# A change to a kernel

A Trainium2 kernel in raw Bass. Each change is traced through the code before it is run; then its result is given, and at the end why.

## The inputs

From the reference program:

~~~python
kernel_name = 'mk_flamingo_gated_d1_seqx_r4_e6a9f2'
~~~

The reference program's inputs, by name, type and shape:

~~~text
x: float32 [4, 512, 256]
ctx_1024: float32 [4, 1024, 256]
g_xattn: float32 [1]
g_ffn: float32 [1]
L0_xattn_cos: float32 [1024, 32]
L0_xattn_sin: float32 [1024, 32]
L0_xattn_ln_lat_g: float32 [256]
L0_xattn_ln_lat_b: float32 [256]
L0_xattn_ln_ctx_g: float32 [256]
L0_xattn_ln_ctx_b: float32 [256]
L0_xattn_Wq: float32 [256, 1024]
L0_xattn_Wkv: float32 [256, 2048]
L0_xattn_Wo: float32 [1024, 256]
L0_xattn_bo: float32 [256]
L0_ffn_w1: float32 [4, 256, 1024]
L0_ffn_b1: float32 [4, 1024]
L0_ffn_w2: float32 [4, 1024, 256]
L0_ffn_b2: float32 [4, 256]
L0_ffn_wr: float32 [256, 4]
L0_ffn_br: float32 [4]
~~~

## The kernel

This version passes the check below. Parts that the changes do not touch are left out, as marked.

~~~python
from contextlib import ExitStack
import concourse.bass as bass
from concourse import mybir
ALU = mybir.AluOpType
ACT = mybir.ActivationFunctionType
F32 = mybir.dt.float32
F32R = mybir.dt.float32r
EPS = 1e-5
CLIP = 11.0
EXP_LOW, EXP_HIGH = 1.6701700790245659e-05, 59874.14171519782
def flamingo_kernel(nc, x, ctx_in, g_xattn, g_ffn, cos, sin, lat_g, lat_b, ctx_g, ctx_b, w_q, w_kv, w_o, b_o,
                    w_1, b_1, w_2, b_2, w_r, b_r, out):
    P = 128
    B, N, D = x.shape
    S = ctx_in.shape[1]
    INNER = w_q.shape[1]
    HALF = cos.shape[1]
    DH = 2 * HALF
    E, _, HID = w_1.shape
    KT = D // P
    UNITS = INNER // (4 * DH)
    UW = 4 * DH
    ST = S // P
    NT = N // P
# ... lines 25 to 28 left out
    MT = HID // P
    EARLY = (B - 1) * NT
    TS = 256
    TOKENS = B * N
    JOBS = (2 * TOKENS) // TS + E - 1
    FULL = (2 * EARLY * P) // TS - E + 1
    OPEN = FULL + E
# ... lines 36 to 41 stand in the diff
            return stack.enter_context(nc.sbuf_tensor(name, [P] + shape, dt))
        def ps(name, width):
            return stack.enter_context(nc.psum_tensor(name, [P, width], F32))
        def sem(name):
            return stack.enter_context(nc.semaphore(name))
        w2all = sb("w2all", [E * 2 * MT * D], F32R)
# ... lines 48 to 51 left out
        lat_t = acts[:, 4 * S:4 * S + 4 * N].rearrange("p (l k n) -> p l k n", l=2, k=KT)
        o_sp = acts[:, 4 * S + 4 * N:].rearrange("p (l q n) -> p l q n", l=2, q=2)
        x_k = acts[:, 4 * S:4 * S + 4 * N].rearrange("p (t l k n) -> p t l k n", t=2, l=2, k=KT)
        q_hid = sb("q_hid", [8 * N], F32R)
        q_sp = q_hid[:, 0:4 * N].rearrange("p (r l n) -> p r l n", r=2, l=2)
        hid_sp = q_hid[:, 0:4 * N].rearrange("p (r l n) -> p r l n", r=4, l=2)
# ... lines 58 to 62 left out
        pall = prob[:].rearrange("p a h n -> p (a h n)")
        wkv_raw = pall.rearrange("p (u k w n) -> p u k w n", u=4, k=KT, w=2)
        acc = sb("acc", [2, 2 * N])
        xacc = sb("xacc", [B * NT, D])
# ... lines 67 to 70 left out
        rows = sb("rows", [4, REC])
        more = sb("more", [4, REC])
# ... lines 73 to 94 left out
        sel = sb("sel", [4, 2, 2])
        target = sb("target", [4, 2], mybir.dt.int32)
        r_keep = sb("r_keep", [48])
# ... lines 98 to 131 left out
        f_neg = f_stats[:, 40:40 + 2 * NT]
        f_mv = f_stats[:, 96:128].rearrange("p (t c) -> p t c", c=2)
        f_rs = f_stats[:, 128:160].rearrange("p (a t) -> p a t", a=2)
# ... lines 135 to 140 stand in the diff
        temp = lat_r[:].rearrange("p t d -> p (t d)")
        blank = temp[:, 760:760 + REC]
        r_counts = temp[:, 0:96]
# ... lines 144 to 165 left out
        y_all = [lat_r[:], acc[:, 0, :].rearrange("p (t d) -> p t d", t=NT), more[:, :, 0:D]]
# ... lines 167 to 170 left out
        mi = ps("mi", N)
        hb = [kv[:], sc[0][:, 0:N], sc[0][:, N:2 * N], pv[:]]
        yb = [sc[1][:, 0:N], sc[1][:, N:2 * N]]
        xs_d = nc.dram_tensor("slots_x", [JOBS * TS, REC], F32)
        ys_d = nc.dram_tensor("tokens_y", [2 * TOKENS, D], F32)
# ... lines 176 to 186 left out
        const2 = sem("const2")
# ... lines 188 to 239 left out
        slots_clear = sem("slots_clear")
# ... lines 241 to 249 left out
        s_tr = sem("s_tr")
        s_high = sem("s_high")
        s_ready = sem("s_ready")
# ... lines 253 to 259 stand in the diff
        cs_out = sem("cs_out")
        y_took = sem("y_took")
        z_took = sem("z_took")
        ld_b2 = sem("ld_b2")
        ld_c = [sem("ld_c0"), sem("ld_c1")]
# ... lines 265 to 270 stand in the diff
        f_ldw = [sem("f_ldw0"), sem("f_ldw1")]
        f_stat = sem("f_stat")
        f_agg = sem("f_agg")
# ... lines 274 to 287 left out
        w_low = sem("w_low")
# ... lines 289 to 294 left out
        h_mm = sem("h_mm")
# ... lines 296 to 299 left out
        y_mm = sem("y_mm")
        fin = sem("fin")
# ... lines 302 to 310 left out
        QH = N // 2
# ... lines 312 to 315 left out
        def wait(eng, semaphore, count):
            if count > 0:
                eng.wait_ge(semaphore, count)
# ... lines 319 to 335 left out
        def piece_raw(piece):
            i = RAW_OF[piece]
            spare = more[:].rearrange("p t d -> p (t d)")[:, 0:1024]
# ... lines 339 to 341 left out
        def piece_of(piece, part):
            if piece < KT:
                return w1_of(0, piece, part)
            at = (piece - KT) * 2048 + part * 1024
# ... lines 346 to 351 stand in the diff
            if part == 0:
                return q_hid[:, 4 * N + k * 1024:4 * N + (k + 1) * 1024]
            return (wq[:].rearrange("p l k n -> p (l k n)"), acts[:, 4 * S + 4 * N:4 * S + 4 * N + 1024])[k]
        def w2_of(e, m, part):
            return w2all[:, bass.ds(e * 4096 + (m // 4 * 2 + part) * 1024 + m % 4 * D, D)]
# ... lines 357 to 368 left out
        def raw_of(job, k):
            if job == 1:
                return wraw[:, k * 1024:(k + 1) * 1024]
            at = (job % 2 * KT + k) * 1024
# ... lines 373 to 395 left out
        def _(sp):
# ... lines 397 to 407 left out
            def load_wo(b, u, last):
# ... lines 409 to 412 left out
                for g in range(4):
                    half, h = g // 2, g % 2
                    at = h * DH + half * 32
                    sp.dma_start(w_raw[g * 32:(g + 1) * 32], w_o[u * UW:(u + 1) * UW, :].rearrange("(q p) n -> p q n", p=P)
                                 [at:at + 32]).then_inc(ld_wo, 16)
# ... lines 418 to 421 left out
            def before():
# ... lines 423 to 429 left out
                sp.dma_start(xacc[:, 0:NT, :], x[0].rearrange("(a p) d -> p a d", p=P)).then_inc(ld_x[0], 16)
# ... lines 431 to 443 left out
                for t in range(1, B):
                    sp.dma_start(xacc[:, t * NT:(t + 1) * NT, :], x[t].rearrange("(a p) d -> p a d", p=P)).then_inc(ld_x[1], 16)
            def step(b, u, s, last):
# ... lines 447 to 454 left out
                    load_ctx(b + 1, i - LOAD)
                if last and i == STEPS:
# ... lines 457 to 462 stand in the diff
                if last and u == UNITS - 1:
                    for piece in LOADS_AT[s]:
                        load_piece(piece, expert[0])
# ... lines 466 to 469 left out
            expert = [None]
            def load_piece(piece, e):
# ... lines 472 to 485 left out
                else:
                    src = w_2[(piece - KT) // 2].rearrange("(h m p) n -> h p m n", h=2, p=P)[(piece - KT) % 2]
                    sp.dma_start(piece_raw(piece).rearrange("p (m n) -> p m n", n=D), src).then_inc(ld_p[i], 16)
            def load_slots(k):
# ... lines 490 to 494 left out
                wait(sp, s_tr, k - 1)
                wait(sp, chosen, k - 1)
                sp.dma_start(x_slots[:, k % 2], xs_d[k * TS:(k + 1) * TS, :].rearrange("(i p) d -> p i d", p=P)
                             ).then_inc(ld_slot[k % 2], 16)
            def load_weights(job):
# ... lines 500 to 506 left out
                else:
                    sp.wait_ge(w_low, job - 2)
                    if job - 2 in SHARED:
                        sp.wait_ge(shared_low, SHARED.index(job - 2) + 1)
                at = job % 2 * KT * 1024
# ... lines 512 to 514 left out
            def load_constant(n):
                if n == 0:
                    sp.wait_ge(p_low, PIECES)
                wait(sp, c_took, 2 * (n - 1))
# ... lines 519 to 521 left out
            def load_tokens(n):
                b, r = n // 2, n % 2
                if n == 0:
                    sp.wait_ge(cs_mm, 1)
                    sp.wait_ge(y_done[0], 32 * ((DONE + 1) // 2))
                    sp.wait_ge(y_done[1], 32 * (DONE // 2))
# ... lines 528 to 539 stand in the diff
            sp.dma_start(b2_rows, b_2[:]).then_inc(ld_b2, 16)
            load_constant(0)
            load_constant(1)
# ... lines 543 to 547 left out
                if 6 <= k < 13:
                    load_constant(2 * (k - 5))
                    load_constant(2 * (k - 5) + 1)
# ... lines 551 to 562 stand in the diff
        def _(pool):
            g = nc.gpsimd
            def ctx_scale(b, t):
# ... lines 566 to 569 left out
            def lat_scale(b):
# ... lines 571 to 574 left out
                def chain(ins):
                    n[0] = n[0] + 1
                    ins.then_inc(l_ch, 1)
                    pool.wait_ge(l_ch, n[0])
# ... lines 579 to 584 left out
                g.tensor_tensor(e1, e2, r, ALU.mult).then_inc(l_scale, 1)
            def wq_low(b, u):
                pool.wait_ge(wq_high, b * UNITS + u + 1)
                g.tensor_tensor(wq[:, 1], w_raw[:], wq[:, 0].bitcast(F32), ALU.subtract).then_inc(wq_ready, 1)
            def wo_low(b, u):
                pool.wait_ge(wo_high, b * UNITS + u + 1)
                g.tensor_tensor(wo[:, 1], w_raw[:], wo[:, 0].bitcast(F32), ALU.subtract).then_inc(wo_ready, 1)
            def rotate(b, u, t):
# ... lines 593 to 595 left out
                wait(pool, rot, n)
                g.tensor_tensor(rot_s[:].rearrange("p (h a c) -> p h a c", h=4, a=2), kh[:, :, ::-1, :],
                                sinb[:, t].unsqueeze(1).to_broadcast([P, 4, 2, HALF]), ALU.mult).then_inc(rot2, 1)
# ... lines 599 to 606 left out
            def rows_scale(lo, hi):
                pool.wait_ge(f_kept, hi // NT)
                n = hi - lo
                g.tensor_tensor(f_rs[:, 0, lo:hi], f_mv[:, lo:hi, 1], eps[:, 0:1].to_broadcast([P, n]), ALU.add).then_inc(f_eps, 1)
                pool.wait_ge(f_eps, 1 if lo == 0 else 2)
                g.tensor_tensor(f_rs[:, 1, lo:hi], f_rs[:, 0, lo:hi], mhalf[:, 0:1].to_broadcast([P, n]),
                                ALU.pow).then_inc(f_rstd, 1)
                if lo == 0:
                    pool.wait_ge(f_rstd, 1)
                    g.tensor_tensor(f_neg, f_mv[:, 0:hi, 0], f_rs[:, 1, 0:hi], ALU.mult).then_inc(neg_mean, 1)
                    pool.wait_ge(neg_mean, 1)
                    g.tensor_scalar(f_neg, f_neg, -1.0, None, ALU.mult).then_inc(neg_mean, 1)
            def scatter(n):
# ... lines 620 to 626 stand in the diff
                    pool.wait_ge(rows_out, NT)
                if n == 16:
                    pool.wait_ge(rec_out, 3)
# ... lines 630 to 633 left out
            def scatter_late(n):
                j, r = EARLY + n // 2, n % 2
                if n == 0:
                    pool.wait_ge(r_routed, 2)
                    pool.wait_ge(rec_out, 4)
                g.indirect_dma_start(xs_d[:], bass.IndirectOffsetOnAxis(ap=route[:, r, j:j + 1], axis=0),
                                     scatter_row(j), None,
# ... lines 641 to 646 stand in the diff
                                         bounds_check=2 * TOKENS - 1, oob_is_err=False).then_inc(y_done[k % 2], 16)
            def w1_low(job, chunk):
                k, cols = chunk // 2, slice(chunk % 2 * 512, (chunk % 2 + 1) * 512)
# ... lines 650 to 654 left out
                low = g.tensor_tensor(w1_of(job, k, 1)[:, cols], raw_of(job, k)[:, cols],
                                      w1_of(job, k, 0)[:, cols].bitcast(F32), ALU.subtract)
                if chunk == (2 if job in SHARED else 3):
                    low.then_inc(w_low, 1)
            def before():
# ... lines 660 to 663 left out
                g.memset(more[:], 0.0).then_inc(f_norm, NT)
# ... lines 665 to 667 left out
                g.affine_select(out=ident[:], in_=ident[:], compare_op=ALU.not_equal, fill=1.0, base=0,
                                pattern=[[-1, P]], channel_multiplier=1).then_inc(const, 1)
                g.affine_select(out=tri[:], in_=ones[:], compare_op=ALU.is_gt, fill=0.0, base=0,
                                pattern=[[1, P]], channel_multiplier=-1).then_inc(const2, 1)
                g.iota(index[:], pattern=[[1, 24]], base=0, channel_multiplier=0,
                       allow_small_or_imprecise_dtypes=True).then_inc(const2, 1)
                g.iota(spans[:], pattern=[[TS, 6]], base=TS, channel_multiplier=0,
                       allow_small_or_imprecise_dtypes=True).then_inc(const2, 1)
                g.iota(token[:], pattern=[[P, B * NT]], base=-FAR, channel_multiplier=1,
                       allow_small_or_imprecise_dtypes=True).then_inc(const2, 1)
                g.iota(below[:], pattern=[[1, E + 1], [-1, E]], base=0, channel_multiplier=0,
                       allow_small_or_imprecise_dtypes=True).then_inc(const2, 1)
                pool.wait_ge(const2, 5)
                g.tensor_scalar(below[:], below[:], 0.0, None, ALU.is_gt).then_inc(const2, 1)
# ... lines 682 to 692 left out
            def step(b, u, s, last):
# ... lines 694 to 712 left out
                if last and i == STEPS:
                    pool.wait_ge(l_tr, 2 * B)
                    g.memset(blank, 0.0).then_inc(zeroed, 1)
# ... lines 716 to 718 left out
            for job in range(1, JOBS):
                for chunk in range(3 if job in SHARED else 4):
                    w1_low(job, chunk)
                for n in range(*LATE_SCATTERS.get(job, (0, 0))):
                    scatter_late(n)
                if job == 2:
# ... lines 725 to 732 stand in the diff
            def bcast(v):
                return v.rearrange("(a n) -> a n", a=1).to_broadcast([P, v.shape[0]])
            def k_split(b, u, t):
                act.wait_ge(k_tr, kv_no(b, u, t) + 1)
                a.activation(k_part(u, t, 0), tr[:, 0:UW].rearrange("p (j s) -> p j s", j=2), ACT.Copy).then_inc(k_out, 1)
            def kv_evac(b, u, t):
                act.wait_ge(kv_ready, kv_no(b, u, t) + 1)
                wait(act, rot2, kv_no(b, u, t))
                bank = kv_bank(b, u, t)
                a.activation(k_raw[:], bank[:, 0:UW], ACT.Copy).then_inc(kraw_out, 1)
                a.activation(val[:, u % 2, t, :], bank[:, UW:2 * UW], ACT.Copy).then_inc(kv_out, 1)
            def ctx_affine(b, t, bank, high=True):
                act.wait_ge(c_tr, tile_no(b, t) + 1)
                wait(act, c_ready, tile_no(b, t))
                for dst in ((ctx_t[:, 0, :, t * P:(t + 1) * P], c_aff) if high else (c_aff,)):
                    for k in range(KT):
                        last = a.activation(dst[:, k, :], bank[:, k * P:(k + 1) * P], ACT.Identity,
                                            scale=affine[:, 2, k:k + 1], bias=affine[:, 3, k:k + 1])
                last.then_inc(c_affd, 1)
            def lat_affine(b, hf, bank):
                act.wait_ge(l_tr, b * 2 + hf + 1)
                wait(act, l_ready, b * 2 + hf)
                if hf == 0 and b:
                    act.wait_ge(f_lmm, 2 * b + 1)
                for dst in (lat_t[:, 0, :, hf * QH:(hf + 1) * QH], l_aff):
                    for k in range(KT):
                        last = a.activation(dst[:, k, :], bank[:, k * QH:(k + 1) * QH], ACT.Identity,
                                            scale=affine[:, 0, k:k + 1], bias=affine[:, 1, k:k + 1])
                last.then_inc(l_affd, 1)
            def o_round(b, p):
                act.wait_ge(o_norm, pair_no(b, p) + 1)
                a.activation(o_sp[:, 0, p % 2, :], recip[:], ACT.Copy).then_inc(o_high, 1)
# ... lines 765 to 770 left out
            def wq_round(b, u):
                act.wait_ge(ld_wq, (b * UNITS + u + 1) * 16)
                a.activation(wq[:, 0], w_raw[:], ACT.Copy).then_inc(wq_high, 1)
            def wo_round(b, u):
                act.wait_ge(ld_wo, (b * UNITS + u + 1) * 64)
                a.activation(wo[:, 0], w_raw[:], ACT.Copy).then_inc(wo_high, 1)
            def q_round(b, p):
                act.wait_ge(q_mm, pair_no(b, p) + 1)
                a.activation(q_sp[:, p % 2, 0, :], mi[:], ACT.Copy).then_inc(q_high, 1)
# ... lines 780 to 834 left out
            def step(b, u, s, last):
# ... lines 836 to 863 left out
                if last and i == R_RANK + 1:
                    act.wait_ge(f_diff, 1)
                    a.activation(f_tmp[:, 0:EARLY, :], f_logit[:, 0:EARLY, :], ACT.Exp).then_inc(f_exp, 1)
# ... lines 867 to 877 left out
            def gelu(n):
                job, m = n // MT, n % MT
                act.wait_ge(h_mm, n + 1)
                h = hidden_bank(n)[:, 0:TS]
                a.activation(h, h, ACT.Gelu, bias=b1k[:, n:n + 1]).then_inc(h_act, 1)
                if m in ACT_HIGHS:
                    act.wait_ge(h_act, n + 1)
                    wait(act, y_mm, n - 3)
                    a.activation(hid_sp[:, n % 4, 0, 0:TS], h, ACT.Identity, bias=ngbk[:, n:n + 1]).then_inc(h_higha, 1)
            def bias_gelu(lo, hi, part):
# ... lines 888 to 890 left out
                a.activation(ngbk[:, lo:hi], gbk[:, lo:hi], ACT.Copy, scale=-1.0).then_inc(ngbk_done, 1)
# ... lines 892 to 894 left out
            for n in range(JOBS * MT):
# ... lines 896 to 907 left out
                if job == LATE_RANK and m == 0:
                    x_out(B, 0, tr[:], 0)
                    x_out(B, 1, mi[:], 1)
                if job == LATE_RANK + 1 and m == 6:
                    act.wait_ge(f_diff, 2)
# ... lines 913 to 926 stand in the diff
            v = nc.vector
            def ctx_stats(b, t):
                dve.wait_ge(ld_ctx[t % 4], b * (16 * ST // 4) + 16 * (t // 4 + 1))
                v.bn_stats(c_bn[:, t % 4, :], rows[:, t % 4, 0:D]).then_inc(c_st, 1)
            def ctx_aggregate(b, t):
                v.bn_aggr(c_mv[:, t % 4, :], c_bn[:, t % 4, :]).then_inc(c_ag, 1)
            def ctx_norm(b, t):
                dve.wait_ge(c_rstd, tile_no(b, t) + 1)
                v.tensor_scalar(rows[:, t % 4, 0:D], rows[:, t % 4, 0:D], c_mv[:, t % 4, 0:1], c_rs[:, t % 4, 1:2],
                                ALU.subtract, ALU.mult).then_inc(c_norm, 1)
            def ctx_low(b, t):
                dve.wait_ge(c_affd, tile_no(b, t) + 1)
                v.tensor_tensor(ctx_t[:, 1, :, t * P:(t + 1) * P], c_aff[:], ctx_t[:, 0, :, t * P:(t + 1) * P].bitcast(F32),
                                ALU.subtract).then_inc(c_ready, 1)
            def ctx_split(t):
# ... lines 942 to 944 left out
                v.tensor_tensor(ctx_t[:, 1, :, t * P:(t + 1) * P], c_aff[:], ctx_t[:, 0, :, t * P:(t + 1) * P].bitcast(F32),
                                ALU.subtract).then_inc(c_ready, 1)
            def k_low(b, u, t):
                dve.wait_ge(k_out, kv_no(b, u, t) + 1)
                v.tensor_tensor(k_part(u, t, 1), tr[:, 0:UW].rearrange("p (j s) -> p j s", j=2),
                                k_part(u, t, 0).bitcast(F32), ALU.subtract).then_inc(k_ready, 1)
            def lat_stats(b, t):
                first = b == 0
                dve.wait_ge(ld_x[0 if first else 1], 16 if first else 16 * (B - 1))
                row = xacc[:, b * NT + t, :]
                v.bn_stats(l_bn[:, t, :], row).then_inc(l_st, 1)
            def lat_aggregate(b, t):
                v.bn_aggr(l_mv[:, t, :], l_bn[:, t, :]).then_inc(l_ag, 1)
            def lat_norm(b, t):
                dve.wait_ge(l_scale, b + 1)
                row = xacc[:, b * NT + t, :]
                v.tensor_scalar(lat_r[:, t, :], row, l_mv[:, t, 0:1], l_rs[:, 0, t:t + 1],
                                ALU.subtract, ALU.mult).then_inc(l_norm, 1)
            def lat_low(b, hf):
                dve.wait_ge(l_affd, b * 2 + hf + 1)
                sl = slice(hf * QH, (hf + 1) * QH)
                v.tensor_tensor(lat_t[:, 1, :, sl], l_aff[:], lat_t[:, 0, :, sl].bitcast(F32),
                                ALU.subtract).then_inc(l_ready, 1)
# ... lines 968 to 1019 left out
            def residual(b, u, hf, bank=mi):
                dve.wait_ge(wo_mm, (b * UNITS + u) * 2 + hf + 1)
                dst = xacc[:, b * NT + 2 * hf:b * NT + 2 * hf + 2, :]
# ... lines 1023 to 1161 left out
            def rows_bias(j, first):
                if first == 0:
                    dve.wait_ge(ld_bo, 16)
                row = row_at(xacc, j)
# ... lines 1166 to 1170 left out
            def rows_keep(b):
                dve.wait_ge(f_agg, b * NT + NT)
                dst = f_mv[:, b * NT:(b + 1) * NT, :]
# ... lines 1174 to 1186 left out
            def logits(b, hf):
                dve.wait_ge(f_lmm, 2 * b + hf + 2)
                at = b * NT + 2 * hf
# ... lines 1190 to 1196 left out
            def chain(ins):
                n_chain[0] += 1
                ins.then_inc(f_chain, 1)
                dve.wait_ge(f_chain, n_chain[0])
# ... lines 1201 to 1255 left out
            def route_slots():
# ... lines 1257 to 1264 left out
                v.tensor_copy(route[:, :, 0:EARLY], r_slot[:, :, 0:EARLY]).then_inc(r_routed, 1)
# ... lines 1266 to 1276 left out
            def tile_biases(lo, hi):
                K = hi - lo
                held = r_owner[:, lo:hi]
                v.tensor_tensor(mine[:, lo:hi, :], held.unsqueeze(2).to_broadcast([P, K, E]),
                                index[:, 0:E].unsqueeze(1).to_broadcast([P, K, E]), ALU.is_equal).then_inc(mine_out, 1)
                b1e = b1t[:].rearrange("p (e m) -> p e m", e=E)
                for e in range(E):
                    ins = v.scalar_tensor_tensor(r_bias[:, e, 0:K], held.unsqueeze(2).to_broadcast([P, K, MT]), float(e),
                                                 b1e[:, e].unsqueeze(1).to_broadcast([P, K, MT]), ALU.is_equal, ALU.mult)
                chain(ins)
                v.tensor_reduce(b1k[:, lo * MT:hi * MT].rearrange("p (k m) -> p k m", m=MT),
# ... lines 1288 to 1294 stand in the diff
                chain(v.tensor_copy(r_counts[:, 0:2 * NT * E], mi[:, 2 * P:2 * P + 2 * NT * E]))
                totals = r_counts[:, NT * E:2 * NT * E].rearrange("p (t e) -> p e t", e=E)
                chain(v.tensor_reduce(r_num, totals, mybir.AxisListType.X, ALU.add))
                chain(v.tensor_tensor(r_num, r_num, r_rem, ALU.add))
                chain(v.tensor_tensor(r_over[:, :, 0:2], r_num.unsqueeze(2).to_broadcast([P, E, 2]),
                                      spans[:, 0:2].unsqueeze(1).to_broadcast([P, E, 2]), ALU.is_gt))
                chain(v.tensor_reduce(r_tiles, r_over[:, :, 0:2], mybir.AxisListType.X, ALU.add))
                chain(v.tensor_tensor(r_prod[:, 0:E], below[:, 0:E], r_tiles.unsqueeze(1).to_broadcast([P, E, E]), ALU.mult))
# ... lines 1303 to 1308 left out
            def late_places():
                place = r_counts[:, 0:NT * E].rearrange("p (t e) -> p t e", e=E)
                at, fit = r_pos[:, 0:NT], r_fit[:, 0:NT]
# ... lines 1312 to 1318 left out
            def late_slots():
                places(r_pos[:, 0:NT], f_rank[:, EARLY:, :], NT)
                v.tensor_copy(route[:, :, EARLY:], r_slot[:, :, 0:NT]).then_inc(r_routed, 1)
# ... lines 1322 to 1328 left out
            def piece_low(piece):
                dve.wait_ge(p_high, piece + 1)
                v.tensor_tensor(piece_of(piece, 1), piece_raw(piece), piece_of(piece, 0).bitcast(F32),
                                ALU.subtract).then_inc(p_low, 1)
            def slots_low(k):
                dve.wait_ge(s_high, k + 1)
                v.tensor_tensor(x_k[:, k % 2, 1], slot_bank(k)[:].rearrange("p (k n) -> p k n", k=KT), x_k[:, k % 2, 0].bitcast(F32),
                                ALU.subtract).then_inc(s_ready, 1)
# ... lines 1337 to 1349 left out
            def constant(n):
# ... lines 1351 to 1355 left out
                for i in range(2):
                    src, c = w2_st[:, n % 2, i], gb[:, e * MT + 2 * q + i:e * MT + 2 * q + i + 1]
                    if n == i == 0:
                        v.tensor_scalar(c_part, src, c, None, ALU.mult).then_inc(c_took, 1)
                    else:
                        dve.wait_ge(c_took, 2 * n + i)
                        v.scalar_tensor_tensor(c_part, src, c, c_part, ALU.mult, ALU.add).then_inc(c_took, 1)
            def constant_sum():
                dve.wait_ge(cs_mm, 1)
                v.tensor_scalar(csum, mi[:, 0:D], fgate, None, ALU.mult).then_inc(cs_out, 1)
                dve.wait_ge(cs_out, 1)
            def finish(t):
                dst = xacc[:, t * NT:(t + 1) * NT, :]
                v.tensor_tensor(dst, dst, csum.unsqueeze(1).to_broadcast([P, NT, D]), ALU.add).then_inc(fin, 1)
            def hidden(n):
                dve.wait_ge(h_act, n + 1)
                wait(dve, y_mm, n - 3)
                m = n % MT
                src, dst, c = hidden_bank(n)[:, 0:TS], hid_sp[:, n % 4], gbk[:, n:n + 1]
                if m in ACT_HIGHS:
                    dve.wait_ge(h_higha, n // MT * len(ACT_HIGHS) + ACT_HIGHS.index(m) + 1)
                else:
                    v.tensor_scalar(dst[:, 0, 0:TS], src, c, None, ALU.subtract).then_inc(h_high, 1)
                    own = [q for q in range(MT) if q not in ACT_HIGHS]
                    dve.wait_ge(h_high, n // MT * len(own) + own.index(m) + 1)
                v.scalar_tensor_tensor(dst[:, 1, 0:TS], src, c, dst[:, 0, 0:TS].bitcast(F32),
                                       ALU.subtract, ALU.subtract).then_inc(h_ready, 1)
            def shared_part(job):
                dve.wait_ge(w_high, job * 4)
                v.tensor_tensor(w1_of(job, 1, 1)[:, 512:1024], raw_of(job, 1)[:, 512:1024],
                                w1_of(job, 1, 0)[:, 512:1024].bitcast(F32), ALU.subtract).then_inc(shared_low, 1)
            def copy_slots(k):
                dve.wait_ge(y_mm, (k + 1) * MT)
                wait(dve, y_done[k % 2], 32 * (k // 2))
                for i in range(2):
                    last = v.tensor_scalar(y_st[:, k % 2, i], yb[k % 2][:, i * D:(i + 1) * D], sel[:, k % 4, i, 0:1], None,
                                           ALU.mult)
                last.then_inc(y_copied, 1)
            def add_tokens(n):
                b = n // 2
                dve.wait_ge(ld_y[n % 3], 16 * (n // 3 + 1))
                dve.wait_ge(fin, B)
# ... lines 1398 to 1409 stand in the diff
                job, m = n // MT, n % MT
                if n == OPEN * MT:
                    dve.wait_ge(gbk_done, 2)
# ... lines 1413 to 1416 left out
                    normalise(B - 1, PAIRS - 1)
                if n == 2:
                    o_low(B - 1, PAIRS - 1)
# ... lines 1420 to 1431 stand in the diff
                        rows_stats(EARLY + t, t)
                if job == 1 and m == 0:
                    dve.wait_ge(f_stat, B * NT)
# ... lines 1435 to 1437 left out
                if job == 1 and m in (6, 7):
                    late_norm(EARLY + 2 * (m - 6))
# ... lines 1440 to 1453 left out
                if job == LATE_RANK + 2:
                    if m == 5:
                        last_gates(EARLY, B * NT)
                    if m == 6:
                        late_slots()
                        records(EARLY)
# ... lines 1460 to 1464 left out
                    constant(2 * (job - 6) + m - 5)
                if job == 14 and m == 7:
# ... lines 1467 to 1479 stand in the diff
            def three(dst, lhs, rhs, start, stop, **kw):
                mm(dst, lhs(0), rhs(0), start=start, stop=False, **kw)
                mm(dst, lhs(0), rhs(1), start=False, stop=False, **kw)
                return mm(dst, lhs(1), rhs(0), start=False, stop=stop, **kw)
            def ctx_turn(b, t, bank):
                pe.wait_ge(c_norm, tile_no(b, t) + 1)
                for k in range(KT):
                    last = nc.tensor.transpose(bank[:, k * P:(k + 1) * P], rows[:, t % 4, k * P:(k + 1) * P], ident[:])
# ... lines 1488 to 1502 left out
            def kv_make(b, u, t):
                pe.wait_ge(c_ready, tile_no(b, t) + 1)
                wait(pe, rot1, t - 1 if is_first(b, u) else kv_no(b, u, t))
# ... lines 1506 to 1510 left out
            def k_turn(b, u, t):
                pe.wait_ge(rot, kv_no(b, u, t) + 1)
                wait(pe, k_ready, kv_no(b, u, t))
# ... lines 1514 to 1516 left out
            def score(b, u, s, i):
# ... lines 1518 to 1522 left out
                wait(pe, exp_done[i], step_no(b, u, s))
# ... lines 1524 to 1529 left out
            def values(b, u, s):
# ... lines 1531 to 1535 left out
                for i in range(2):
                    pe.wait_ge(clamped[i], step_no(b, u, s) + 1)
                    for g in range(4):
                        half, h = g // 2, g % 2
                        at = (2 * j + h) * DH + half * 32
# ... lines 1541 to 1543 left out
            def denominators(b, p):
                for i in range(2):
                    pe.wait_ge(summed[i], (pair_no(b, p) + 1) * 3)
                    for g in range(4):
                        half, h = g // 2, g % 2
                        at = h * N + half * QH
# ... lines 1550 to 1552 left out
            def direct(b, u, s):
# ... lines 1554 to 1558 left out
                for i in range(2):
                    for g in range(4):
                        half, h = g // 2, g % 2
                        at = h * N + half * QH
# ... lines 1563 to 1587 left out
            def count_slots():
                pe.wait_ge(r_masked, 1)
                pe.wait_ge(const2, 3)
                at = UW + EARLY * E
# ... lines 1592 to 1597 left out
            def late_counts():
                pe.wait_ge(r_masked, 2)
                at, end = 2 * P, 2 * P + NT * E
# ... lines 1601 to 1690 left out
            def hidden(n):
                job, m = n // MT, n % MT
                if m == 0:
                    pe.wait_ge(s_ready, job + 1)
                    if job:
                        pe.wait_ge(w_low, job)
# ... lines 1697 to 1706 left out
                for k in range(KT):
                    last = three(hidden_bank(n)[:, 0:TS], lambda l: w1_of(job, k, l)[:, m * P:(m + 1) * P],
                                 lambda l: x_k[:, job % 2, l, k, :], k == 0, k == KT - 1)
                last.then_inc(h_mm, 1)
            expert = [None]
            def outputs(n):
                job, m = n // MT, n % MT
# ... lines 1714 to 1716 left out
                if m == 0:
                    wait(pe, y_copied, job - 1)
                    if job in (0, OPEN):
# ... lines 1720 to 1727 stand in the diff
                pe.wait_ge(c_took, 2 * E * NT)
                pe.wait_ge(ld_b2, 16)
                mm(mi[:, 0:D], ones[:], c_part, start=True, stop=False)
                mm(mi[:, 0:D], ones[0:E, :], b2_rows, start=False, stop=True).then_inc(cs_mm, 1)
# ... lines 1732 to 1737 left out
            for n in range(JOBS * MT):
                job, m = n // MT, n % MT
# ... lines 1740 to 1752 left out
                if job == LATE_RANK - 1 and m == 5:
# ... lines 1754 to 1757 left out
                    x_turn(1, mi)
                if job == LATE_RANK - 1 and m == 7:
                    pe.wait_ge(f_raw, 2 * B + 2)
                    router(B, 0, mi, 0, 0)
                    router(B, 1, mi, 1, 2)
                if job == LATE_RANK and m == 5:
                    pe.wait_ge(f_lout, 2 * B + 2)
# ... lines 1765 to 1770 stand in the diff
def kernel(**inputs):
    import numpy as np
    import concourse.bacc as bacc
# ... lines 1774 to 1784 left out
~~~

## The check

Each version is built for the chip and then run in the instruction-level simulator with its race detector on. The run must end, and the outputs must be finite and agree with the reference within bounds. A version can fail by a data race, a semaphore race, a deadlock, NaN or inf, wrong values, a read of memory that it has not written, or a refusal by the build. The simulator fills memory that was never written with NaN and refuses most reads of bytes that still belong to an earlier tile.

## Change 1, to the kernel above

~~~diff
--- before.py
+++ after.py
@@ -36,6 +36,7 @@
     DONE = (2 * EARLY * P) // TS + E
     REC = D + 2 * E
     FAR = 4 * TOKENS
+    LAST = JOBS - 1
     assert (P, KT, ST, NT, STEPS, DH, N) == (128, 2, 8, 4, ST, 64, 512)
     with ExitStack() as stack:
         def sb(name, shape, dt=F32):
@@ -135,6 +136,11 @@
         c_part = recip[:, 0:D]
         csum = recip[:, D:2 * D]
         b2_rows = k_raw[0:E]
+        z_rows = pall[:, 0:2 * 4 * D].rearrange("p (r i d) -> p r i d", r=2, d=D)
+        slot_no = pall[:, 4 * N:5 * N]
+        hot = q_hid[:, 4 * N:6 * N].rearrange("p (i n) -> p i n", i=2)
+        y_sp = q_hid[:, 6 * N:8 * N].rearrange("p (i l d) -> p i l d", i=2, l=2)
+        local = r_keep[:, 28:32].rearrange("p (a i) -> p a i", a=2)
         w2_st = acc[:, 0, :].rearrange("p (b m n) -> p b m n", b=2, m=2)
         xt_raw = [l_aff[:], w_raw[:]]
         y_st = acc[:, 1, :].rearrange("p (b i n) -> p b i n", b=2, i=2)
@@ -253,7 +259,7 @@
         y_copied = sem("y_copied")
         y_done = [sem("y_done0"), sem("y_done1")]
         ld_y = [sem(f"ld_y{i}") for i in range(3)]
-        ld_z = [sem(f"ld_z{i}") for i in range(NT)]
+        ld_z = sem("ld_z")
         gbk_done = sem("gbk_done")
         ngbk_done = sem("ngbk_done")
         cs_mm = sem("cs_mm")
@@ -265,6 +271,9 @@
         c_took = sem("c_took")
         chosen = sem("chosen")
         late_scattered = sem("late_scattered")
+        hot_ready = sem("hot_ready")
+        y_high = sem("y_high")
+        y_late = sem("y_late")
         rec_out = sem("rec_out")
         g_eps = sem("g_eps")
         g_rstd = sem("g_rstd")
@@ -346,6 +355,10 @@
             return w2all[:, at:at + 1024]
         def hidden_bank(n):
             return sc[1][:, N:2 * N] if n in (3, 7) else hb[n % 4]
+        def out_of(job, i):
+            if job == LAST and i:
+                return mi[:, 0:D]
+            return yb[job % 2][:, i * D:(i + 1) * D]
         def w1_of(job, k, part):
             if job % 2 == 0:
                 return acts[:, (part * KT + k) * 1024:(part * KT + k + 1) * 1024]
@@ -457,6 +470,10 @@
                     sp.wait_ge(zeroed, 1)
                     sp.dma_start(xs_d[:].rearrange("(t p) d -> p t d", p=P),
                                  blank.unsqueeze(1).to_broadcast([P, JOBS * TS // P, REC])).then_inc(slots_clear, 16)
+                    for r in range(2):
+                        at = r * TOKENS + (B - 1) * N
+                        sp.dma_start(ys_d[at:at + N, :].rearrange("(t p) d -> p t d", p=P),
+                                     blank[:, 0:D].unsqueeze(1).to_broadcast([P, NT, D])).then_inc(slots_clear, 16)
                 if last and i == 3 * STEPS - 3:
                     sp.wait_ge(r_owned, 1)
                     expert[0] = sp.value_load(owner[0:1, 0:1], min_val=0, max_val=E - 1)
@@ -528,12 +545,13 @@
                 wait(sp, y_took, n - 2)
                 at = r * TOKENS + b * N
                 sp.dma_start(y_all[n % 3], ys_d[at:at + N, :].rearrange("(i p) d -> p i d", p=P)).then_inc(ld_y[n % 3], 16)
-            def load_last(i):
-                if i == 0:
-                    sp.wait_ge(y_done[0], 32 * ((JOBS + 1) // 2))
-                    sp.wait_ge(y_done[1], 32 * (JOBS // 2))
-                at = (B - 1) * N + i * P
-                sp.dma_start(rows[:, i, 0:D], ys_d[at:at + P, :]).then_inc(ld_z[i], 16)
+            def load_last():
+                sp.wait_ge(y_done[0], 32 * (JOBS // 2))
+                sp.wait_ge(y_done[1], 32 * (JOBS // 2))
+                sp.wait_ge(w_low, JOBS - 1)
+                for r in range(2):
+                    at = r * TOKENS + (B - 1) * N
+                    sp.dma_start(z_rows[:, r], ys_d[at:at + N, :].rearrange("(i p) d -> p i d", p=P)).then_inc(ld_z, 16)
             attention(before, step)
             load_weights(2)
             sp.wait_ge(rot, B * BS)
@@ -551,12 +569,14 @@
             for n in range(2 * (B - 1)):
                 load_tokens(n)
             for b in range(B - 1):
-                sp.wait_ge(y_took, 2 * b + 2)
+                if b == B - 2:
+                    load_last()
+                    sp.wait_ge(y_late, 2)
+                else:
+                    sp.wait_ge(y_took, 2 * b + 2)
                 sp.dma_start(out[b].rearrange("(a p) d -> p a d", p=P), xacc[:, b * NT:(b + 1) * NT, :]).then_inc(stored, 16)
-            for i in range(NT):
-                load_last(i)
             for i in range(0, NT, 2):
-                sp.wait_ge(z_took, 2 * i + 2)
+                sp.wait_ge(z_took, 2 + i // 2 + 1)
                 sp.dma_start(out[B - 1][i * P:(i + 1) * P, :], xacc[:, EARLY + i, :]).then_inc(stored, 16)
             sp.wait_ge(stored, 16 * (B - 1 + NT))
         @block.gpsimd
@@ -620,7 +640,7 @@
                 j, r = (n // 2 + (2 * NT, 0, NT)[n // 8]) % EARLY, n % 2
                 if n == 0:
                     pool.wait_ge(r_routed, 1)
-                    pool.wait_ge(slots_clear, 16)
+                    pool.wait_ge(slots_clear, 48)
                     pool.wait_ge(rec_out, 1)
                 if n == 8:
                     pool.wait_ge(rec_out, 2)
@@ -641,6 +661,8 @@
                                      bounds_check=JOBS * TS - 1, oob_is_err=False).then_inc(late_scattered, 16)
             def scatter_y(k):
                 pool.wait_ge(y_copied, k + 1)
+                if k == 0:
+                    pool.wait_ge(slots_clear, 48)
                 for i in range(2):
                     g.indirect_dma_start(ys_d[:], bass.IndirectOffsetOnAxis(ap=target[:, k % 4, i:i + 1], axis=0),
                                          y_st[:, k % 2, i, :], None,
@@ -725,8 +747,16 @@
                     rows_scale(EARLY, B * NT)
                 if job > 1:
                     scatter_y(job - 2)
+            g.iota(slot_no, pattern=[[1, N]], base=0, channel_multiplier=0,
+                   allow_small_or_imprecise_dtypes=True).then_inc(const2, 1)
             scatter_y(JOBS - 2)
-            scatter_y(JOBS - 1)
+            for r in range(2):
+                n = 2 * (B - 2) + r
+                pool.wait_ge(ld_y[n % 3], 16 * (n // 3 + 1))
+                pool.wait_ge(fin, B)
+                wait(pool, y_late, r)
+                dst = xacc[:, (B - 2) * NT:(B - 1) * NT, :]
+                g.tensor_tensor(dst, dst, y_all[n % 3], ALU.add).then_inc(y_late, 1)
         @block.scalar
         def _(act):
             a = nc.scalar
@@ -913,14 +943,12 @@
                     a.activation(f_tmp[:, EARLY:, :], f_logit[:, EARLY:, :], ACT.Exp).then_inc(f_exp, 1)
                 if job == LATE_RANK + 5 and m == 6:
                     bias_gelu(OPEN * MT, JOBS * MT, 1)
-            act.wait_ge(y_done[0], 32 * ((JOBS + 1) // 2))
-            act.wait_ge(y_done[1], 32 * (JOBS // 2))
-            act.wait_ge(y_took, 2 * (B - 1))
-            for i in range(NT):
-                at = TOKENS + (B - 1) * N + i * P
-                act.dma_start(more[:, i, 0:D], ys_d[at:at + P, :]).then_inc(ld_z[i], 16)
+            act.wait_ge(y_mm, JOBS * MT)
+            for i in range(2):
+                a.activation(y_sp[:, i, 0], out_of(LAST, i), ACT.Copy,
+                             scale=sel[:, LAST % 4, i, 0:1]).then_inc(y_high, 1)
             for i in range(1, NT, 2):
-                act.wait_ge(z_took, 2 * i + 2)
+                act.wait_ge(z_took, 2 + i // 2 + 1)
                 act.dma_start(out[B - 1][i * P:(i + 1) * P, :], xacc[:, EARLY + i, :]).then_inc(stored, 16)
         @block.vector
         def _(dve):
@@ -1288,7 +1316,7 @@
                                 r_bias[:, :, 0:K].rearrange("p e k m -> p k m e"),
                                 mybir.AxisListType.X, ALU.add).then_inc(r_biased, 1)
             def route_biases():
-                dve.wait_ge(slots_clear, 16)
+                dve.wait_ge(slots_clear, 48)
                 tile_biases(0, OPEN)
             def late_spill():
                 dve.wait_ge(r_count, 2)
@@ -1398,12 +1426,29 @@
                 wait(dve, y_took, n)
                 dst = xacc[:, b * NT:(b + 1) * NT, :]
                 v.tensor_tensor(dst, dst, y_all[n % 3], ALU.add).then_inc(y_took, 1)
-            def add_last(i):
-                dve.wait_ge(ld_z[i], 16 * 2)
-                row = xacc[:, EARLY + i, :]
-                for r in range(2):
-                    wait(dve, z_took, 2 * i + r)
-                    v.tensor_tensor(row, row, (rows, more)[r][:, i, 0:D], ALU.add).then_inc(z_took, 1)
+            def last_places():
+                chain(v.tensor_scalar(local[:, 0], sel[:, LAST % 4, :, 1], float(FAR - (B - 1) * N), None, ALU.add))
+                chain(v.tensor_scalar(local[:, 1], local[:, 0], float(TOKENS), -float(TOKENS), ALU.is_ge, ALU.mult))
+                chain(v.tensor_tensor(local[:, 0], local[:, 0], local[:, 1], ALU.add))
+            def one_hot(i):
+                if i == 0:
+                    dve.wait_ge(const2, 7)
+                    dve.wait_ge(h_mm, LAST * MT)
+                v.tensor_scalar(hot[:, i], slot_no, local[:, 0, i:i + 1], None, ALU.is_equal).then_inc(hot_ready, 1)
+            def split_last(i):
+                dve.wait_ge(y_high, i + 1)
+                v.scalar_tensor_tensor(y_sp[:, i, 1], out_of(LAST, i), sel[:, LAST % 4, i, 0:1],
+                                       y_sp[:, i, 0].bitcast(F32), ALU.mult, ALU.subtract).then_inc(y_copied, 1)
+            def add_rows(r):
+                dve.wait_ge(ld_z, 32)
+                wait(dve, z_took, r)
+                dst = xacc[:, EARLY:, :]
+                v.tensor_tensor(dst, dst, z_rows[:, r], ALU.add).then_inc(z_took, 1)
+            def add_last(half):
+                dve.wait_ge(cs_mm, half + 2)
+                dve.wait_ge(z_took, 2)
+                dst = xacc[:, EARLY + 2 * half:EARLY + 2 * half + 2, :].rearrange("p t d -> p (t d)")
+                v.tensor_tensor(dst, dst, hb[half][:], ALU.add).then_inc(z_took, 1)
             piece_low(PIECES - 1)
             dve.wait_ge(gbk_done, 1)
             for n in range(JOBS * MT):
@@ -1420,12 +1465,14 @@
                 if n == 4:
                     residual(B - 1, UNITS - 1, 0)
                     residual(B - 1, UNITS - 1, 1, pv)
-                if m == 2 and job:
+                if job and m == (1 if job == LAST else 2):
                     copy_slots(job - 1)
                 if m == 3 and job + 1 < JOBS:
                     slots_low(job + 1)
                 if m == 4 and job + 1 < JOBS:
                     choose(job + 1)
+                    if job + 1 == LAST:
+                        last_places()
                 if job == 0 and m in (6, 7):
                     dve.wait_ge(wo_out, B * UNITS * 2)
                     for t in range(2 * m - 12, 2 * m - 10):
@@ -1467,13 +1514,19 @@
                     constant_sum()
                 if job in (15, 16) and m in (5, 7):
                     finish(2 * (job - 15) + m // 7)
-                if job == 17 and m in (5, 7):
-                    add_tokens(m // 7)
-                if job == 18 and m % 2:
-                    add_tokens(2 + m // 2)
-            copy_slots(JOBS - 1)
-            for i in range(NT):
-                add_last(i)
+                if job == LAST - 1 and m > 4:
+                    add_tokens(m - 5)
+                if job == LAST and m == 2:
+                    add_tokens(3)
+                if job == LAST and m in (4, 5):
+                    one_hot(m - 4)
+            dve.wait_ge(y_mm, JOBS * MT)
+            for i in range(2):
+                split_last(i)
+            for r in range(2):
+                add_rows(r)
+            for half in range(2):
+                add_last(half)
         @block.tensor
         def _(pe):
             mm = nc.tensor.matmul
@@ -1720,8 +1773,8 @@
                         pe.wait_ge(r_owned, 1 + job // OPEN)
                     expert[0] = pe.value_load(expert_of(job), min_val=0, max_val=E - 1)
                 for i in range(2):
-                    last = three(yb[job % 2][:, i * D:(i + 1) * D], lambda l: hid_sp[:, n % 4, l, i * P:(i + 1) * P],
-                                 lambda l: w2_of(expert[0], m, l), m == 0 and i == 0, m == MT - 1 and i == 1,
+                    last = three(out_of(job, i), lambda l: hid_sp[:, n % 4, l, i * P:(i + 1) * P],
+                                 lambda l: w2_of(expert[0], m, l), m == 0 and (i == 0 or job == LAST), m == MT - 1 and (i == 1 or job == LAST),
                                  skip_group_check=True)
                 last.then_inc(y_mm, 1)
             def constants():
@@ -1765,6 +1818,19 @@
                     late_counts()
                 if job == 14 and m == 4:
                     constants()
+            pe.wait_ge(hot_ready, 2)
+            for half in range(2):
+                for i in range(2):
+                    for l in range(2):
+                        if half == l == 0:
+                            pe.wait_ge(y_high, i + 1)
+                        if half == 0 and l == 1:
+                            pe.wait_ge(y_copied, JOBS - 1 + i + 1)
+                        for t in range(2):
+                            at = (2 * half + t) * P
+                            last = mm(hb[half][:, t * D:(t + 1) * D], hot[:, i, at:at + P], y_sp[:, i, l, :],
+                                      start=i == l == t == 0, stop=i == l == t == 1, skip_group_check=True)
+                last.then_inc(cs_mm, 1)
 INPUTS = ["x", "ctx_1024", "g_xattn", "g_ffn", "L0_xattn_cos", "L0_xattn_sin", "L0_xattn_ln_lat_g", "L0_xattn_ln_lat_b",
           "L0_xattn_ln_ctx_g", "L0_xattn_ln_ctx_b", "L0_xattn_Wq", "L0_xattn_Wkv", "L0_xattn_Wo", "L0_xattn_bo",
           "L0_ffn_w1", "L0_ffn_b1", "L0_ffn_w2", "L0_ffn_b2", "L0_ffn_wr", "L0_ffn_br"]
~~~

### Trace

1. Hunks in order.
 - `LAST = JOBS - 1`.
 - New views: `z_rows` and `slot_no` in `pall`, `hot` and `y_sp` in `q_hid`, `local` in `r_keep[28:32]`.
 - `ld_z` becomes one semaphore; `hot_ready`, `y_high`, `y_late` are new.
 - `out_of` sends half 1 of the last job to `mi`.
 - Two DMAs zero the last batch's rows of `ys_d`; `slots_clear` now reaches 48.
 - `load_last` is rewritten; the SP store tail changes.
 - Pool: waits of 48, a new iota, no scatter of the last job, two adds on `xacc`.
 - ACT: a rounding tail replaces its loads. DVE: `last_places`, `one_hot`, `split_last`, `add_rows`, `add_last`; `copy_slots` and `add_tokens` move.
 - PE: start/stop flags and a one-hot matmul tail.

2. Constants. The assert gives N=512, KT=2, NT=4, so D=256. `w2_of` steps 4096 per expert, giving MT=8. The old `add_tokens` calls (2 in job 17, 4 in job 18) make 2(B-1)=6, so B=4, TOKENS=2048, EARLY=12, FAR=8192. With 19 jobs, 16+E-1=19 gives E=4, LAST=18, OPEN=13, DONE=16.

3. Zero fill. Are three DMAs on one semaphore ambiguous? The waits are for 48, the full total, in `scatter`, `scatter_y(0)` and `route_biases`. The Trainium skill's DMA page says only the full count means that the data landed. `blank` stays protected by the same raised wait in `route_biases`, and `scatter_y(0)` cannot write before the zeros land.

4. Does anything early get lost because job 18 is not scattered? Early tokens lie in jobs 0..15 (DONE=16, the count `load_tokens` relies on), so job 18 holds only batch-3 tokens or empty slots.

5. `last_places` arithmetic. `token` starts at `-FAR`, so an empty zero slot stands for target 8192. For r=0: target-1536 lies in 0..511. For r=1: 2048..2559, at least 2048, so 2048 is subtracted. Empty: 6656-2048=4608, no match in 0..511. All exact in fp32. Each step goes through `chain`, which waits, so `one_hot` reads finished values. Whether `choose` waits for `sel` is in left-out lines, as are any other uses of `r_keep[28:32]`.

6. `hot` covers `q_hid[2048:3072]` and `y_sp` 3072:4096; both are high weights of odd jobs, job 17 last. `one_hot(0)` waits `h_mm` 144, which is every hidden matmul of job 17. `y_sp` is written after `y_mm` 152. Job 18 weights sit in `acts`. Both views are F32R, so the matmul operands are rounded outputs. No overlap survives.

7. `slot_no` is `pall[2048:2560]`. If raw weights sit there by the visible `at=(job%2*KT+k)*1024`, this is job 17's k=0, read by ACT and then by Pool's `w1_low(17)`; the iota comes after `scatter_y(16)`, whose `y_copied` 17 DVE raises in job 17, after PE waited `w_low` 17. The visible `const2` increments are 5+1=6, so the iota makes 7, the value awaited. Lines 682-692 are left out; nothing printed adds another.

8. `z_rows` is `pall[0:2048]`, job 18's raw weights on that layout. `load_last` waits `w_low` 18, Pool's share. Could a `shared_part(18)` on DVE, if there is one, still be reading? `y_done[1]` 288 needs `scatter_y(17)`, which needs `copy_slots(17)` on DVE in job 18, after PE already needed job 18's lows. It closes through `y_copied`.

9. `y_done` totals: even jobs 0..16 are nine, so 288; odd 1..17 are nine, 288. `32 * (JOBS // 2)` = 288 for both. Pool issues `scatter_y(17)` after the loop, before its adds, so SP's wait is met.

10. Token loads. DVE adds n=0,1,2 at job 17 m=5,6,7 and n=3 at job 18 m=2: `y_took` reaches 4. SP load 3 needs 1, load 4 needs 2, load 5 needs 3. Pool adds n=4 (`ld_y[1]` 32) and n=5 (`ld_y[2]` 32), with `y_late` 1 between them. Rows 8..11 of `xacc` are past `finish`, by `fin` 4. Stores: out[0] waits 2, out[1] waits 4, out[2] waits `y_late` 2. No count is missing. SP issues `load_last` before waiting `y_late`, and Pool's adds wait for neither `ld_z` nor a later SP step, so no cycle forms there.

11. Does `copy_slots(17)` at m=1 (n=145) lock? It waits `y_mm` 144, so outputs(143), whose `h_ready` DVE already produced. PE must first run only a few hidden steps, whose four rotating banks allow it. `y_done[1]` 256 needs `scatter_y(15)`, issued in Pool's job 17. `one_hot` then waits for the iota, behind `scatter_y(16)`, which needs only `y_copied` 17. No loop appears.

12. Job 18 outputs. i=0 goes to `yb[0]`, i=1 to `mi[:,0:256]`. `mi` was last read by `constant_sum`, before `copy_slots(16)` on DVE; PE waits `y_copied` 17. Both banks now get their own start at m=0 and stop at m=7. The PSUM page's rule that the first matmul of a group must clear `has_written` holds in each bank.

13. The ACT/DVE split. ACT reads `yb[0]`, increments `y_high`, then reads `mi`. `split_last(0)` reads `yb[0]` meanwhile: a different bank. `split_last(1)` waits 2. Each DVE instruction has one PSUM tensor, as the PSUM page demands. Copy with a [P,1] scale is within what the ScalarE page describes.

14. PE tail. `y_copied`: 18 copies plus 2 splits; PE awaits 19 and 20. Does it overwrite live hidden banks `hb[0]`, `hb[1]`? `y_high` 1 follows `y_mm` 152, after all `h_ready`. Within a bank, start is set only at i=l=t=0; the t=1 columns find cleared bits and overwrite, then accumulate, one bank of 512 columns per half. High plus low times 1.0 restores the value.

15. `cs_mm` goes 1, 2, 3; `add_last` awaits 2 and 3, reading `hb[0]` while PE may write `hb[1]`. `add_rows` takes `z_took` to 2 with a wait between; `add_last` makes 3 and 4. Stores wait 3, 3, 4, 4, matching rows 0,1 and 2,3. `stored` is 3+2+2=7, times 16.

16. Weighing. No printed line shows a fault. The riskiest access is DVE's `hot` write over job 17's weights, closed by `dve.wait_ge(h_mm, LAST * MT)`; next is `z_rows` over raw weights, closed by the `w_low` and `y_done` waits. Residual doubt rests on left-out lines (`choose`, `r_keep`, further `const2` increments). The forecast is a pass.

Verdict before the run: it passes the check (chance of passing: 77 in 100).

### Result

The version passed the check.

## Why change 1 passed

A near version failed with a data race:

~~~text
PsumBankConflict: PSUM bank conflict (core 0): DVE READ(sc1) and the earlier Activation READ(sc1) both use PSUM bank 2, partitions 0-31, and nothing orders them: the earlier instruction is Activation instruction #1269 and engine DVE is only synchronized with Activation instructions through #1268.
Prior Instruction I-4893 : ACT Activation out=[dt.float32r@q_hid_set+3584:[[4096, 128], [1, 256]]] in=[dt.float32@sc1_set+256:[[1024, 128], [1, 256]], 0, dt.float32@sel_set+10:[[16, 128], [1, 1]], 0] func=ActivationFunctionType.Copy  update:S[y_high]++1
[cut]
~~~

From that version to this one:

~~~diff
--- before.py
+++ after.py
@@ -356,4 +356,8 @@
         def hidden_bank(n):
             return sc[1][:, N:2 * N] if n in (3, 7) else hb[n % 4]
+        def out_of(job, i):
+            if job == LAST and i:
+                return mi[:, 0:D]
+            return yb[job % 2][:, i * D:(i + 1) * D]
         def w1_of(job, k, part):
             if job % 2 == 0:
@@ -942,5 +946,5 @@
             act.wait_ge(y_mm, JOBS * MT)
             for i in range(2):
-                a.activation(y_sp[:, i, 0], yb[LAST % 2][:, i * D:(i + 1) * D], ACT.Copy,
+                a.activation(y_sp[:, i, 0], out_of(LAST, i), ACT.Copy,
                              scale=sel[:, LAST % 4, i, 0:1]).then_inc(y_high, 1)
             for i in range(1, NT, 2):
@@ -1434,5 +1438,5 @@
             def split_last(i):
                 dve.wait_ge(y_high, i + 1)
-                v.scalar_tensor_tensor(y_sp[:, i, 1], yb[LAST % 2][:, i * D:(i + 1) * D], sel[:, LAST % 4, i, 0:1],
+                v.scalar_tensor_tensor(y_sp[:, i, 1], out_of(LAST, i), sel[:, LAST % 4, i, 0:1],
                                        y_sp[:, i, 0].bitcast(F32), ALU.mult, ALU.subtract).then_inc(y_copied, 1)
             def add_rows(r):
@@ -1770,6 +1774,6 @@
                     expert[0] = pe.value_load(expert_of(job), min_val=0, max_val=E - 1)
                 for i in range(2):
-                    last = three(yb[job % 2][:, i * D:(i + 1) * D], lambda l: hid_sp[:, n % 4, l, i * P:(i + 1) * P],
-                                 lambda l: w2_of(expert[0], m, l), m == 0 and i == 0, m == MT - 1 and i == 1,
+                    last = three(out_of(job, i), lambda l: hid_sp[:, n % 4, l, i * P:(i + 1) * P],
+                                 lambda l: w2_of(expert[0], m, l), m == 0 and (i == 0 or job == LAST), m == MT - 1 and (i == 1 or job == LAST),
                                  skip_group_check=True)
                 last.then_inc(y_mm, 1)
~~~

The easiest place to break is the new tail where ACT and DVE both read job 18's output from PSUM. ACT issues two copies, each ending `.then_inc(y_high, 1)`. `split_last(i)` waits only `y_high, i + 1`, so `split_last(0)` may run beside ACT's second copy.

In the near version both halves lay in `yb[LAST % 2]`, which is `sc[1][:, 0:N]`. The message shows ACT reading `sc1_set+256` into `q_hid_set+3584`, the i=1 copy, with DVE ordered only through ACT #1268, one instruction short of #1269. The DVE reader of sc1 is likely `split_last(0)`; its own line is cut. The rule comes from the message and the Trainium skill's PSUM page: two engines on one bank and quadrant must be ordered, even for reads on disjoint columns.

This version closes it with `if job == LAST and i: return mi[:, 0:D]`. The second copy reads `mi`, a separate PSUM tensor, and `split_last(1)` waits for 2.

Splitting the accumulator required a clear in each bank, which `m == 0 and (i == 0 or job == LAST)` gives. `mi` is free by then: `constant_sum` read it before `copy_slots(16)` on DVE, and PE waits `y_copied` 17 before job 18's first output.

On a chip. No chip run of this version is shown, and a pass in the simulator leaves that open.

The trace in hindsight. The forecast was right, and step 13 decided it: it set ACT's read of `mi` against DVE's read of `yb[0]` and found different banks. Step 12 supplied the separate start flags and the earlier release of `mi`. 

The recounts hold: `y_done` 288 and 288, `y_copied` 19 and 20, `cs_mm` 2 and 3, `stored` 7 times 16. The message's `sel_set+10` also fits LAST % 4 = 2 with i = 1.

Steps 5, 7 and 8 leaned on left-out lines: `choose`, `r_keep[28:32]`, further `const2` increments, the raw-weight layout and where `shared_part` is called. The pass settles these doubts for the simulator. Step 16 ranked the `hot` and `z_rows` writes above the bank that the near version broke.

To carry over. When a new tail lets ACT and DVE walk the pieces of one PSUM result in a pipeline, check that the piece one engine reads lies in another bank than the piece the other may be reading, and that each bank's accumulation then has its own start.
